# A change to a kernel

A Trainium2 kernel in Tile. Each change is traced through the code before it is run; then its result is given, and at the end why.

## The inputs

From the reference program:

~~~python
kernel_name = 'mk_sandwich_d2_jaxref_r8_b8f403'
~~~

The reference program's inputs, by name, type and shape:

~~~text
L0_attn_x: float32 [4, 1024, 128]
L0_attn_W_in: float32 [512, 128]
L0_attn_conv_w: float32 [256, 1, 3]
L0_attn_conv_b: float32 [256]
L0_attn_W_xproj: float32 [40, 256]
L0_attn_W_dt: float32 [256, 8]
L0_attn_b_dt: float32 [256]
L0_attn_A_log: float32 [256, 16]
L0_attn_D: float32 [256]
L0_attn_W_out: float32 [128, 256]
L0_ffn_gate_w: float32 [8, 128]
L0_ffn_W1: float32 [8, 128, 512]
L0_ffn_b1: float32 [8, 512]
L0_ffn_W2: float32 [8, 512, 128]
L0_ffn_b2: float32 [8, 128]
L0_ffn_sW1: float32 [128, 512]
L0_ffn_sb1: float32 [512]
L0_ffn_sW2: float32 [512, 128]
L0_ffn_sb2: float32 [128]
L1_attn_Wq: float32 [128, 512]
L1_attn_Wkv: float32 [128, 1024]
L1_attn_Wout: float32 [512, 128]
L1_attn_lambda_q1: float32 [32]
L1_attn_lambda_k1: float32 [32]
L1_attn_lambda_q2: float32 [32]
L1_attn_lambda_k2: float32 [32]
L1_attn_gamma: float32 [64]
L1_ffn_ln1_w: float32 [128]
L1_ffn_ln1_b: float32 [128]
L1_ffn_ln2_w: float32 [128]
L1_ffn_ln2_b: float32 [128]
L1_ffn_smha_sim: float32 [128, 8]
L1_ffn_smha_gates: float32 [8]
L1_ffn_q_proj: float32 [8, 128, 128]
L1_ffn_k_proj: float32 [8, 128, 128]
L1_ffn_v_proj: float32 [8, 128, 128]
L1_ffn_o_proj: float32 [8, 128, 128]
L1_ffn_moe_sim: float32 [128, 8]
L1_ffn_moe_gates: float32 [8]
L1_ffn_w1: float32 [8, 128, 128]
L1_ffn_w2: float32 [8, 128, 128]
~~~

## The kernel

This version passes the check below.

~~~python
import math
from contextlib import ExitStack
import concourse.bass as bass
import concourse.tile as tile
from concourse import mybir
from concourse._compat import with_exitstack
from concourse.masks import make_causal_mask, make_identity
F32 = mybir.dt.float32
AF = mybir.ActivationFunctionType
ALU = mybir.AluOpType
AX = mybir.AxisListType
PSUM = bass.MemoryType.PSUM
DRAM = bass.MemoryType.DRAM
P = 128
B, T, C = 4, 1024, 128
NB = T // P
HALF = 512
LN_EPS = 1e-5
NS, DTR, DE = 16, 8, 256
NPROJ = DTR + 2 * NS
E, FF = 8, 512
NK = FF // P
H, HD = 8, 32
LAMBDA_INIT = 0.8 - 0.6 * math.exp(-0.3 * 1)
RMS_EPS = 1e-8
V_CW, V_CB, V_BDT, V_D, V_A = 0, 3, 4, 5, 6
NV = V_A + NS
def bc(ap, shape):
    return ap.unsqueeze(len(shape) - 1).to_broadcast(shape)
@with_exitstack
def model_kernel(ctx: ExitStack, tc: tile.TileContext, a: dict, out: bass.AP, phases: int = 4):
    nc = tc.nc
    const = ctx.enter_context(tc.tile_pool(name="const", bufs=1))
    small = ctx.enter_context(tc.tile_pool(name="small", bufs=3))
    x_d = a["x"].rearrange("b (n p) c -> b p n c", p=P)
    out_d = out.rearrange("b (n p) c -> b p n c", p=P)
    xs = [const.tile([P, NB, C], F32, name=f"x{b}") for b in range(B)]
    nc.sync.dma_start(xs[0], x_d[0])
    wa = tc.alloc_tile_pool(name="wa", bufs=1, side="right")
    def load(pool, name, shape, src, eng):
        t = pool.tile(shape, F32, name=name)
        eng.dma_start(t, src)
        return t
    vec = load(wa, "vec", [P, 2, NV], a["vec"].rearrange("(h p) v -> p h v", p=P), nc.scalar)
    w_in = load(wa, "w_in", [P, 2 * DE * 1], a["w_in"][:, 0 : 2 * DE], nc.scalar)
    w_x = load(wa, "w_x", [P, 2, NPROJ], a["w_x"].rearrange("(h p) r -> p h r", p=P), nc.scalar)
    w_dt = load(wa, "w_dt", [DTR, DE], a["w_dt"], nc.scalar)
    w_o = load(wa, "w_o", [P, 2, C], a["w_o"].rearrange("(h p) c -> p h c", p=P), nc.scalar)
    for b in range(1, B):
        nc.sync.dma_start(xs[b], x_d[b])
    gate_w = load(wa, "gate_w", [P, E], a["gate_w"], nc.sync)
    b1 = load(wa, "b1", [P, (E + 1) * NK], a["b1"], nc.sync)
    b2 = load(wa, "b2", [E + 1, C], a["b2"], nc.sync)
    w1 = wa.tile([P, E + 1, FF], F32, name="w1")
    w2 = wa.tile([P, E + 1, NK, C], F32, name="w2")
    nc.sync.dma_start(w1[:, 0:E, :], a["w1"].rearrange("e c f -> c e f"))
    nc.sync.dma_start(w1[:, E, :], a["sw1"])
    nc.sync.dma_start(w2[:, 0:E, :, :], a["w2"].rearrange("e (k p) c -> p e k c", p=P))
    nc.sync.dma_start(w2[:, E, :, :], a["sw2"].rearrange("(k p) c -> p k c", p=P))
    ident = const.tile([P, P], F32, name="ident")
    make_identity(nc, ident)
    eps = const.tile([P, 1], F32, name="eps")
    nc.vector.memset(eps, LN_EPS)
    before = const.tile([P, E, E], F32, name="before")
    nc.vector.memset(before, 0.0)
    for e in range(1, E):
        nc.vector.memset(before[:, e, 0:e], 1.0)
    sel = const.tile([E + 1, E, P], F32, name="sel")
    nc.vector.tensor_copy(sel, bc(ident[0 : E + 1, 0:E], [E + 1, E, P]))
    def ln_stats(src, n):
        st = small.tile([P, NB, 6], F32, name="ln_st")
        mv = small.tile([P, NB, 2], F32, name="ln_mv")
        for i in range(n):
            nc.vector.bn_stats(st[:, i, :], src[:, i, :])
            nc.vector.bn_aggr(mv[:, i, :], st[:, i, :])
        sd = small.tile([P, NB], F32, name="ln_sd")
        nc.scalar.activation(sd[:, 0:n], mv[:, 0:n, 1], AF.Sqrt, bias=eps)
        rs = small.tile([P, NB], F32, name="ln_rs")
        nc.vector.reciprocal(rs[:, 0:n], sd[:, 0:n])
        return mv, rs
    def layernorm(dst, src, n):
        mv, rs = ln_stats(src, n)
        for i in range(n):
            nc.vector.tensor_scalar(
                dst[:, i, :], src[:, i, :], mv[:, i, 0:1], rs[:, i : i + 1], ALU.subtract, ALU.mult
            )
    def add_layernorm(dst, src, n, pool):
        y = pool.tile([P, n, C], F32, name="ln_y")
        layernorm(y, src, n)
        nc.vector.tensor_tensor(dst, dst, y, ALU.add)
    def transpose_blocks(dst, src, n, pool, tag):
        for g in range(0, n, 4):
            ps = pool.tile([P, HALF], F32, name="tr_ps", tag=tag)
            m = min(4, n - g)
            for i in range(m):
                nc.tensor.transpose(ps[:, i * P : (i + 1) * P], src[:, g + i, :], ident)
            nc.scalar.copy(dst[:, g * P : (g + m) * P], ps[:, 0 : m * P])
    def top2(dst, v, n, pool):
        shape = [P, n, E, E]
        other = v.unsqueeze(2).to_broadcast(shape)
        own = v.unsqueeze(3).to_broadcast(shape)
        gt = pool.tile(shape, F32, name="t2_gt")
        eq = pool.tile(shape, F32, name="t2_eq")
        nc.vector.tensor_tensor(gt, other, own, ALU.is_gt)
        nc.vector.tensor_tensor(eq, other, own, ALU.is_equal)
        nc.vector.tensor_tensor(eq, eq, before.unsqueeze(1).to_broadcast(shape), ALU.mult)
        nc.vector.tensor_tensor(gt, gt, eq, ALU.add)
        rank = pool.tile([P, n, E], F32, name="t2_rank")
        nc.vector.tensor_reduce(rank, gt, AX.X, ALU.add)
        nc.vector.tensor_single_scalar(dst, rank, 2.0, ALU.is_lt)
    def normalized(dst, w, n, pool):
        s = pool.tile([P, n], F32, name="nm_s")
        nc.vector.tensor_reduce(s, w, AX.X, ALU.add)
        r = pool.tile([P, n], F32, name="nm_r")
        nc.vector.reciprocal(r, s)
        nc.vector.tensor_tensor(dst, w, bc(r, [P, n, E]), ALU.mult)
    with ExitStack() as ph:
        p1 = ph.enter_context(tc.tile_pool(name="m1", bufs=1))
        p2 = ph.enter_context(tc.tile_pool(name="m2", bufs=2))
        ps = ph.enter_context(tc.tile_pool(name="m_ps", bufs=4, space=PSUM))
        ps_y = ph.enter_context(tc.tile_pool(name="m_psy", bufs=1, space=PSUM))
        dr = ph.enter_context(tc.tile_pool(name="m_dram", bufs=2, space=DRAM))
        neg_a = wa.tile([P, 2, NS], F32, name="neg_a")
        nc.scalar.activation(neg_a, vec[:, :, V_A : V_A + NS], AF.Exp)
        nc.vector.tensor_scalar_mul(neg_a, neg_a, -1.0)
        for b in range(B):
            xn = p1.tile([P, NB, C], F32, name="m_xn")
            layernorm(xn, xs[b], NB)
            xnT = p1.tile([P, T], F32, name="m_xnT")
            transpose_blocks(xnT, xn, NB, ps, "mps")
            u = p1.tile([P, 2, T + 2], F32, name="m_u")
            nc.gpsimd.memset(u[:, :, 0:1], 0.0)
            nc.gpsimd.memset(u[:, :, T + 1 : T + 2], 0.0)
            zs = p2.tile([P, 2, T], F32, name="m_zs")
            for j in range(4):
                for h in range(2):
                    cols = slice(h * HALF, (h + 1) * HALF)
                    pp = ps.tile([P, HALF], F32, name="m_pp", tag="mps")
                    nc.tensor.matmul(pp, w_in[:, j * P : (j + 1) * P], xnT[:, cols], start=True, stop=True)
                    if j < 2:
                        nc.vector.tensor_copy(u[:, j, 1 + h * HALF : 1 + (h + 1) * HALF], pp)
                    else:
                        nc.scalar.activation(zs[:, j - 2, cols], pp, AF.Silu)
            uc = p2.tile([P, 2, T], F32, name="m_uc")
            for j in range(2):
                cv = p2.tile([P, T], F32, name="m_cv", tag="m_tmp")
                nc.vector.tensor_scalar_mul(cv, u[:, j, 0:T], vec[:, j, V_CW : V_CW + 1])
                for k in range(1, 3):
                    nc.vector.scalar_tensor_tensor(
                        cv, u[:, j, k : k + T], vec[:, j, V_CW + k : V_CW + k + 1], cv, ALU.mult, ALU.add
                    )
                nc.scalar.activation(uc[:, j, :], cv, AF.Silu, bias=vec[:, j, V_CB : V_CB + 1])
            proj = p1.tile([NPROJ, T], F32, name="m_proj")
            for h in range(2):
                cols = slice(h * HALF, (h + 1) * HALF)
                pp = ps.tile([P, HALF], F32, name="m_pp", tag="mps")
                for j in range(2):
                    nc.tensor.matmul(pp[0:NPROJ, :], w_x[:, j, :], uc[:, j, cols], start=j == 0, stop=j == 1)
                nc.scalar.copy(proj[:, cols], pp[0:NPROJ, :])
            bc_d = dr.tile([NPROJ, T], F32, name="m_bcd")
            nc.sync.dma_start(bc_d, proj)
            delta = p2.tile([P, 2, T], F32, name="m_delta")
            du = p2.tile([P, 2, T], F32, name="m_du")
            for j in range(2):
                ex = p2.tile([P, T], F32, name="m_ex", tag="m_tmp")
                lg = p2.tile([P, T], F32, name="m_lg", tag="m_lg", bufs=1)
                bdt = vec[:, j, V_BDT : V_BDT + 1]
                for h in range(2):
                    cols = slice(h * HALF, (h + 1) * HALF)
                    pp = ps.tile([P, HALF], F32, name="m_pp", tag="mps")
                    nc.tensor.matmul(pp, w_dt[:, j * P : (j + 1) * P], proj[0:DTR, cols], start=True, stop=True)
                    nc.scalar.activation(ex[:, cols], pp, AF.Abs, bias=bdt)
                    nc.vector.tensor_scalar(delta[:, j, cols], pp, bdt, 0.0, ALU.add, ALU.max)
                nc.scalar.activation(ex, ex, AF.Exp, scale=-1.0)
                nc.scalar.activation(lg, ex, AF.Ln, bias=1.0)
                nc.vector.tensor_tensor(delta[:, j, :], delta[:, j, :], lg, ALU.add)
                nc.vector.tensor_scalar(lg, ex, 1.0, -1.0, ALU.add, ALU.add)
                nc.vector.tensor_tensor(ex, ex, lg, ALU.subtract)
                nc.vector.tensor_tensor(delta[:, j, :], delta[:, j, :], ex, ALU.add)
                nc.vector.tensor_tensor(du[:, j, :], delta[:, j, :], uc[:, j, :], ALU.mult)
            y_ps = [ps_y.tile([P, T], F32, name=f"m_y{j}") for j in range(2)]
            for n in range(NS):
                bt = p2.tile([P, T], F32, name="m_bt")
                nc.sync.dma_start(bt, bc_d[DTR + n, :].partition_broadcast(P))
                ct = p2.tile([P, T], F32, name="m_ct")
                nc.sync.dma_start(ct, bc_d[DTR + NS + n, :].partition_broadcast(P))
                for j in range(2):
                    da = p2.tile([P, T], F32, name="m_da")
                    nc.scalar.activation(da, delta[:, j, :], AF.Exp, scale=neg_a[:, j, n : n + 1])
                    hb = p2.tile([P, T], F32, name="m_hb")
                    nc.vector.tensor_tensor(hb, du[:, j, :], bt, ALU.mult)
                    hh = p2.tile([P, T], F32, name="m_hh")
                    nc.vector.tensor_tensor_scan(hh, da, hb, 0.0, ALU.mult, ALU.add)
                    nc.vector.tensor_tensor(hb, hh, ct, ALU.mult)
                    for h in range(2):
                        cols = slice(h * HALF, (h + 1) * HALF)
                        nc.tensor.matmul(y_ps[j][:, cols], ident, hb[:, cols], start=n == 0, stop=n == NS - 1)
            y = uc
            for j in range(2):
                nc.vector.scalar_tensor_tensor(
                    y[:, j, :], uc[:, j, :], vec[:, j, V_D : V_D + 1], y_ps[j], ALU.mult, ALU.add
                )
                nc.vector.tensor_tensor(y[:, j, :], y[:, j, :], zs[:, j, :], ALU.mult)
            for g in range(2):
                po = ps.tile([P, 4, C], F32, name="m_po", tag="mps")
                for i in range(4):
                    t0 = (g * 4 + i) * P
                    for j in range(2):
                        nc.tensor.matmul(po[:, i, :], y[:, j, t0 : t0 + P], w_o[:, j, :], start=j == 0, stop=j == 1)
                add_layernorm(xs[b][:, g * 4 : g * 4 + 4, :], po, 4, small)
    wb = ctx.enter_context(tc.tile_pool(name="wb", bufs=1, reuse_waits="tile"))
    w_q = load(wb, "w_q", [P, 2 * H * HD], a["w_q"], nc.sync)
    w_kv = load(wb, "w_kv", [P, 4 * H * HD], a["w_kv"], nc.sync)
    w_out = load(wb, "w_out", [P, 4, C], a["w_out"].rearrange("(k p) c -> p k c", p=P), nc.sync)
    lams = load(wb, "lams", [P, 4, HD], a["lams"].partition_broadcast(P).rearrange("p (k d) -> p k d", k=4), nc.sync)
    gam = load(wb, "gam", [P, 1], a["gam"].unsqueeze(1), nc.sync)
    lnw = load(wb, "lnw", [P, 4, C], a["lnw"].partition_broadcast(P).rearrange("p (k d) -> p k d", k=4), nc.sync)
    sims = load(wb, "sims", [P, 2 * E], a["sims"], nc.sync)
    gates = load(wb, "gates", [P, 2 * E], a["gates"].partition_broadcast(P), nc.sync)
    ew = {}
    for nm in ("q_proj", "k_proj", "v_proj", "o_proj", "e_w1", "e_w2"):
        ew[nm] = load(wb, nm, [P, E, P], a[nm].rearrange("e c h -> c e h"), nc.sync)
    def expert_bcast(combT, e, cols, pool, tag):
        k = combT.shape[0]
        bp = pool.tile([P, HALF], F32, name="eb_ps", tag=tag)
        nc.tensor.matmul(bp, sel[0:k, e, :], combT[:, cols], start=True, stop=True)
        return bp
    def comb_transpose(dst, src, k, pool, tag):
        for g in range(2):
            tp = pool.tile([P, HALF], F32, name="ct_ps", tag=tag)
            for i in range(4):
                nc.tensor.transpose(tp[0:k, i * P : (i + 1) * P], src[:, g * 4 + i, :], ident)
            nc.scalar.copy(dst[:, g * HALF : (g + 1) * HALF], tp[0:k, :])
    with ExitStack() as ph:
        p1 = ph.enter_context(tc.tile_pool(name="f1", bufs=1))
        p2 = ph.enter_context(tc.tile_pool(name="f2", bufs=2))
        p3 = ph.enter_context(tc.tile_pool(name="f3", bufs=3))
        ps_h = ph.enter_context(tc.tile_pool(name="f_psh", bufs=3, space=PSUM))
        ps_b = ph.enter_context(tc.tile_pool(name="f_psb", bufs=2, space=PSUM))
        ps_y = ph.enter_context(tc.tile_pool(name="f_psy", bufs=2, space=PSUM))
        ps_t = ph.enter_context(tc.tile_pool(name="f_pst", bufs=1, space=PSUM))
        for b in range(B if phases > 1 else 0):
            xn = p2.tile([P, NB, C], F32, name="f_xn")
            layernorm(xn, xs[b], NB)
            xnT = p2.tile([P, T], F32, name="f_xnT")
            transpose_blocks(xnT, xn, NB, ps_t, "fpt")
            lg = ps_t.tile([P, NB, E], F32, name="f_lg", tag="fpt")
            for i in range(NB):
                nc.tensor.matmul(lg[:, i, :], xnT[:, i * P : (i + 1) * P], gate_w, start=True, stop=True)
            mx = p1.tile([P, NB], F32, name="f_mx")
            nc.vector.tensor_reduce(mx, lg, AX.X, ALU.max)
            pr = p1.tile([P, NB, E], F32, name="f_pr")
            nc.vector.tensor_tensor(pr, lg, bc(mx, [P, NB, E]), ALU.subtract)
            nc.scalar.activation(pr, pr, AF.Exp)
            s2 = p1.tile([P, NB, E], F32, name="f_s2")
            top2(s2, pr, NB, p1)
            nc.vector.tensor_tensor(pr, pr, s2, ALU.mult)
            comb = p1.tile([P, NB, E + 1], F32, name="f_comb")
            nc.vector.memset(comb[:, :, E : E + 1], 1.0)
            normalized(comb[:, :, 0:E], pr, NB, p1)
            combT = p2.tile([E + 1, T], F32, name="f_combT")
            comb_transpose(combT, comb, E + 1, ps_t, "fpt")
            for h in range(2):
                cols = slice(h * HALF, (h + 1) * HALF)
                yp = ps_y.tile([P, HALF], F32, name="f_yp")
                nc.tensor.matmul(yp, b2, combT[:, cols], start=True, stop=False)
                def up(e):
                    ht = p3.tile([P, NK, HALF], F32, name="f_ht")
                    for k in range(NK):
                        hp = ps_h.tile([P, HALF], F32, name="f_hp")
                        nc.tensor.matmul(hp, w1[:, e, k * P : (k + 1) * P], xnT[:, cols], start=True, stop=True)
                        i = e * NK + k
                        nc.scalar.activation(ht[:, k, :], hp, AF.Gelu, bias=b1[:, i : i + 1])
                    if e < E:
                        bp = expert_bcast(combT, e, cols, ps_b, "fpb")
                        nc.vector.tensor_tensor(ht, ht, bp.unsqueeze(1).to_broadcast([P, NK, HALF]), ALU.mult)
                    return ht
                ht = up(0)
                for e in range(E + 1):
                    nxt = up(e + 1) if e < E else None
                    for k in range(NK):
                        nc.tensor.matmul(
                            yp, w2[:, e, k, :], ht[:, k, :], start=False, stop=e == E and k == NK - 1
                        )
                    ht = nxt
                yT = p2.tile([P, 4, P], F32, name="f_yT")
                nc.vector.tensor_copy(yT.rearrange("p a c -> p (a c)"), yp)
                tp = ps_t.tile([P, 4, C], F32, name="f_tp", tag="fpt")
                for i in range(4):
                    nc.tensor.transpose(tp[:, i, :], yT[:, i, :], ident)
                add_layernorm(xs[b][:, h * 4 : h * 4 + 4, :], tp, 4, small)
    wa.release()
    with ExitStack() as ph:
        p1 = ph.enter_context(tc.tile_pool(name="d1", bufs=1))
        p2 = ph.enter_context(tc.tile_pool(name="d2", bufs=2))
        ps_s = ph.enter_context(tc.tile_pool(name="d_pss", bufs=3, space=PSUM))
        ps_t = ph.enter_context(tc.tile_pool(name="d_pst", bufs=1, space=PSUM))
        ps_v = ph.enter_context(tc.tile_pool(name="d_psv", bufs=1, space=PSUM))
        lm = p1.tile([P, 2, HD], F32, name="d_lm")
        nc.vector.tensor_tensor(lm, lams[:, 0:4:2, :], lams[:, 1:4:2, :], ALU.mult)
        le = p1.tile([P, 2], F32, name="d_le")
        nc.vector.tensor_reduce(le, lm, AX.X, ALU.add)
        nc.scalar.activation(le, le, AF.Exp)
        nlam = p1.tile([P, 1], F32, name="d_nlam")
        nc.vector.tensor_tensor(nlam, le[:, 1:2], le[:, 0:1], ALU.subtract)
        nc.vector.tensor_scalar_add(nlam, nlam, -LAMBDA_INIT)
        rows = p1.tile([P, 4], F32, name="d_rows")
        nc.vector.memset(rows, 0.0)
        for r in range(4):
            nc.vector.memset(rows[r * HD : (r + 1) * HD, r : r + 1], 1.0)
        for k in range(4):
            nc.vector.tensor_scalar(w_out[:, k, :], w_out[:, k, :], gam, 1.0 - LAMBDA_INIT, ALU.mult, ALU.mult)
        for b in range(B if phases > 2 else 0):
            xn = p1.tile([P, NB, C], F32, name="d_xn")
            layernorm(xn, xs[b], NB)
            xnT = p1.tile([P, T], F32, name="d_xnT")
            transpose_blocks(xnT, xn, NB, ps_v, "dpv")
            qT = p1.tile([P, 4, T], F32, name="d_qT")
            kT = p1.tile([P, 4, T], F32, name="d_kT")
            for j in range(4):
                for h in range(2):
                    cols = slice(h * HALF, (h + 1) * HALF)
                    for dst, w, sc in ((qT, w_q, HD**-0.5), (kT, w_kv, 1.0)):
                        pp = ps_v.tile([P, HALF], F32, name="d_pp", tag="dpv")
                        nc.tensor.matmul(pp, w[:, j * P : (j + 1) * P], xnT[:, cols], start=True, stop=True)
                        nc.vector.tensor_scalar_mul(dst[:, j, cols], pp, sc)
            v = p1.tile([P, NB, 2 * H * HD], F32, name="d_v")
            for i in range(NB):
                pp = ps_v.tile([P, HALF], F32, name="d_pp", tag="dpv")
                nc.tensor.matmul(pp, xnT[:, i * P : (i + 1) * P], w_kv[:, 2 * H * HD :], start=True, stop=True)
                nc.scalar.copy(v[:, i, :], pp)
            oT = p1.tile([P, 4, T], F32, name="d_oT")
            r12 = p1.tile([P, NB, H, 2], F32, name="d_r12")
            def head_queries(h):
                qz = []
                for s in range(2):
                    j, r = (2 * h + s) // 4, (2 * h + s) % 4
                    t = p2.tile([P, T], F32, name="d_qz", bufs=4)
                    nc.scalar.mul(t, qT[:, j, :], rows[:, r : r + 1])
                    qz.append(t)
                return qz
            def scores(h, qb, qz):
                pe, se = [], small.tile([P, 2], F32, name="d_se", bufs=6)
                for s in range(2):
                    sp = ps_s.tile([P, T], F32, name="d_sp")
                    for c in range(2):
                        cols = slice(c * HALF, (c + 1) * HALF)
                        nc.tensor.matmul(
                            sp[:, cols],
                            qz[s][:, qb * P : (qb + 1) * P],
                            kT[:, h // 2, cols],
                            start=True,
                            stop=True,
                        )
                    m = small.tile([P, 1], F32, name="d_m", bufs=6)
                    nc.vector.tensor_reduce(m, sp, AX.X, ALU.max, negate=True)
                    pt = p2.tile([P, T], F32, name=f"d_pt{s}", tag=f"d_pt{s}", bufs=3 - s)
                    nc.scalar.activation(pt, sp, AF.Exp, bias=m, accum_out=se[:, s : s + 1])
                    pe.append(pt)
                rr = r12[:, qb, h, :]
                nc.vector.reciprocal(rr, se)
                cf = small.tile([P, 1], F32, name="d_cf", bufs=6)
                nc.vector.tensor_scalar(cf, rr[:, 1:2], se[:, 0:1], nlam, ALU.mult, ALU.mult)
                nc.vector.scalar_tensor_tensor(pe[0], pe[1], cf, pe[0], ALU.mult, ALU.add)
                return pe[0]
            def values(h, qb, pw, wT):
                qi = qb % 4
                for c in range(2):
                    tp = ps_t.tile([P, 4, P], F32, name="d_tp")
                    for i in range(4):
                        kb = c * 4 + i
                        nc.tensor.transpose(tp[:, i, :], pw[:, kb * P : (kb + 1) * P], ident)
                    nc.scalar.copy(wT[:, c * 4 : c * 4 + 4, qi * P : (qi + 1) * P], tp)
                if qi < 3:
                    return
                o0 = h % 2 * 64
                op = ps_v.tile([P, HALF], F32, name="d_op", tag="dpv")
                for kb in range(NB):
                    nc.tensor.matmul(
                        op[o0 : o0 + 64, :],
                        v[:, kb, h * 64 : (h + 1) * 64],
                        wT[:, kb, :],
                        start=kb == 0,
                        stop=kb == NB - 1,
                    )
                q0 = (qb - 3) * P
                nc.vector.tensor_copy(oT[o0 : o0 + 64, h // 2, q0 : q0 + HALF], op[o0 : o0 + 64, :])
            wait, wT = None, None
            for h in range(H):
                qz = head_queries(h)
                for qb in range(NB):
                    pw = scores(h, qb, qz)
                    if wait is not None:
                        values(*wait)
                    if qb % 4 == 0:
                        wT = p2.tile([P, NB, HALF], F32, name="d_wT")
                    wait = (h, qb, pw, wT)
            values(*wait)
            at = qT.rearrange("p j t -> p (j t)").rearrange("p (n h d) -> p n h d", h=H, d=2 * HD)
            ss = p1.tile([P, NB, H], F32, name="d_ss")
            for i in range(NB):
                tp = ps_v.tile([P, H, 2 * HD], F32, name="d_tp2", tag="dpv")
                for j in range(4):
                    nc.tensor.transpose(tp[:, 2 * j : 2 * j + 2, :].rearrange("p a c -> p (a c)"), oT[:, j, i * P : (i + 1) * P], ident)
                nc.vector.tensor_tensor(at[:, i, :, :], tp, bc(r12[:, i, :, 0], [P, H, 2 * HD]), ALU.mult)
                sq = p2.tile([P, H, 2 * HD], F32, name="d_sq", tag="d_pt1")
                nc.scalar.activation(sq, at[:, i, :, :], AF.Square)
                nc.vector.tensor_reduce(ss[:, i, :], sq, AX.X, ALU.add)
            nc.scalar.activation(ss, ss, AF.Sqrt, scale=1.0 / (2 * HD))
            nc.vector.tensor_scalar_add(ss, ss, RMS_EPS)
            rn = p1.tile([P, NB, H], F32, name="d_rn")
            nc.vector.reciprocal(rn, ss)
            aT = oT
            for i in range(NB):
                nc.vector.tensor_tensor(at[:, i, :, :], at[:, i, :, :], bc(rn[:, i, :], [P, H, 2 * HD]), ALU.mult)
                tp = ps_v.tile([P, 4, P], F32, name="d_tp3", tag="dpv")
                for j in range(4):
                    nc.tensor.transpose(tp[:, j, :], at[:, i, 2 * j : 2 * j + 2, :].rearrange("p a c -> p (a c)"), ident)
                nc.scalar.copy(aT[:, :, i * P : (i + 1) * P], tp)
            for g in range(2):
                po = ps_v.tile([P, 4, C], F32, name="d_po", tag="dpv")
                for i in range(4):
                    t0 = (g * 4 + i) * P
                    for j in range(4):
                        nc.tensor.matmul(po[:, i, :], aT[:, j, t0 : t0 + P], w_out[:, j, :], start=j == 0, stop=j == 3)
                add_layernorm(xs[b][:, g * 4 : g * 4 + 4, :], po, 4, small)
    with ExitStack() as ph:
        p1 = ph.enter_context(tc.tile_pool(name="r1", bufs=1))
        p2 = ph.enter_context(tc.tile_pool(name="r2", bufs=2))
        ps = ph.enter_context(tc.tile_pool(name="r_ps", bufs=4, space=PSUM))
        ps_2 = ph.enter_context(tc.tile_pool(name="r_ps2", bufs=2, space=PSUM))
        causal = p1.tile([P, P], F32, name="causal")
        make_causal_mask(nc, causal, mask_val=-3.0e38)
        ones = p1.tile([P, P], F32, name="ones")
        nc.vector.memset(ones, 1.0)
        sq = p1.tile([P, 2 * E], F32, name="r_sq")
        nc.vector.tensor_tensor(sq, sims, sims, ALU.mult)
        cs = ps.tile([P, 2 * E], F32, name="r_cs", tag="rps")
        nc.tensor.matmul(cs, ones, sq, start=True, stop=True)
        nc.scalar.activation(sq, cs, AF.Sqrt)
        nc.vector.tensor_scalar_max(sq, sq, 1e-12)
        rq = p1.tile([P, 2 * E], F32, name="r_rq")
        nc.vector.reciprocal(rq, sq)
        simn = p1.tile([P, 2 * E], F32, name="r_simn")
        nc.vector.tensor_tensor(simn, sims, rq, ALU.mult)
        nc.scalar.activation(gates, gates, AF.Sigmoid)
        def affine(t, k):
            for o, op in ((0, ALU.mult), (1, ALU.add)):
                w = lnw[:, k + o, :].unsqueeze(1).to_broadcast([P, NB, C])
                nc.vector.tensor_tensor(t, t, w, op)
        def gating(rw, nT, n, k):
            sq = p2.tile([P, NB, C], F32, name="g_sq", tag="r_big")
            nc.scalar.activation(sq, n, AF.Square)
            nn = p1.tile([P, NB], F32, name="g_nn")
            nc.vector.tensor_reduce(nn, sq, AX.X, ALU.add)
            nc.scalar.activation(nn, nn, AF.Sqrt)
            nc.vector.tensor_scalar_max(nn, nn, 1e-12)
            rn = p1.tile([P, NB], F32, name="g_rn")
            nc.vector.reciprocal(rn, nn)
            lp = ps.tile([P, NB, E], F32, name="g_lp", tag="rps")
            for i in range(NB):
                nc.tensor.matmul(lp[:, i, :], nT[:, i * P : (i + 1) * P], simn[:, k * E : (k + 1) * E], start=True, stop=True)
            l = p1.tile([P, NB, E], F32, name="g_l")
            nc.vector.tensor_tensor(l, lp, bc(rn, [P, NB, E]), ALU.mult)
            nc.vector.tensor_tensor(l, l, gates[:, k * E : (k + 1) * E].unsqueeze(1).to_broadcast([P, NB, E]), ALU.subtract)
            on = p1.tile([P, NB, E], F32, name="g_on")
            nc.vector.tensor_single_scalar(on, l, 0.0, ALU.is_gt)
            no = p1.tile([P, NB], F32, name="g_no")
            nc.vector.tensor_reduce(no, on, AX.X, ALU.max)
            nc.vector.tensor_single_scalar(no, no, 0.0, ALU.is_equal)
            t2 = p1.tile([P, NB, E], F32, name="g_t2")
            top2(t2, l, NB, p1)
            nc.vector.tensor_tensor(t2, t2, bc(no, [P, NB, E]), ALU.mult)
            nc.vector.tensor_tensor(on, on, t2, ALU.max)
            nc.vector.tensor_scalar_max(l, l, 0.0)
            nc.scalar.activation(l, l, AF.Exp)
            nc.vector.tensor_tensor(l, l, on, ALU.mult)
            normalized(rw, l, NB, p1)
        SC = P**-0.5
        for b in range(B if phases > 3 else 0):
            xin = p1.tile([P, NB, C], F32, name="r_xin", bufs=2)
            layernorm(xin, xs[b], NB)
            n1 = p1.tile([P, NB, C], F32, name="r_n", bufs=2)
            layernorm(n1, xin, NB)
            affine(n1, 0)
            nT = p1.tile([P, T], F32, name="r_nT", bufs=2)
            transpose_blocks(nT, n1, NB, ps, "rps")
            rw = p1.tile([P, NB, E], F32, name="r_rw", bufs=2)
            gating(rw, nT, n1, 0)
            def scaled_T(dst, src, i):
                sc = p2.tile([P, E, C], F32, name="r_sc", tag="r_big")
                nc.vector.tensor_tensor(
                    sc, src.unsqueeze(1).to_broadcast([P, E, C]), bc(rw[:, i, :], [P, E, C]), ALU.mult
                )
                tp = ps_2.tile([P, E, P], F32, name="r_tp", tag="rps2")
                for e in range(E):
                    nc.tensor.transpose(tp[:, e, :], sc[:, e, :], ident)
                nc.scalar.copy(dst, tp)
            nsT = p1.tile([P, E, T], F32, name="r_nsT")
            for i in range(NB):
                scaled_T(nsT[:, :, i * P : (i + 1) * P], n1[:, i, :], i)
            qkv = {}
            for nm in ("q_proj", "k_proj", "v_proj"):
                t = p1.tile([P, T], F32, name=f"r_{nm}")
                for h in range(2):
                    cols = slice(h * HALF, (h + 1) * HALF)
                    pp = ps.tile([P, HALF], F32, name="r_pp", tag="rps")
                    for e in range(E):
                        nc.tensor.matmul(pp, ew[nm][:, e, :], nsT[:, e, cols], start=e == 0, stop=e == E - 1)
                    nc.vector.tensor_copy(t[:, cols], pp)
                qkv[nm] = t
            q, k = qkv["q_proj"], qkv["k_proj"]
            v = p1.tile([P, NB * P], F32, name="r_v", bufs=2)
            transpose_blocks(v, qkv["v_proj"].rearrange("p (n c) -> p n c", c=P), NB, ps, "rps")
            hs = p1.tile([P, NB, C], F32, name="r_hs", bufs=2)
            for qb in range(NB):
                nk = (qb + 1) * P
                sp = ps_2.tile([P, T], F32, name="r_sp", tag="rps2")
                for c in range(0, nk, HALF):
                    cols = slice(c, min(c + HALF, nk))
                    nc.tensor.matmul(sp[:, cols], q[:, qb * P : nk], k[:, cols], start=True, stop=True)
                nc.vector.tensor_tensor(sp[:, qb * P : nk], sp[:, qb * P : nk], causal, ALU.add)
                m = small.tile([P, 1], F32, name="r_m")
                nc.vector.tensor_reduce(m, sp[:, 0:nk], AX.X, ALU.max)
                nc.vector.tensor_scalar_mul(m, m, -SC)
                pt = p2.tile([P, T], F32, name="r_pt")
                se = small.tile([P, 1], F32, name="r_se")
                nc.scalar.activation(pt[:, 0:nk], sp[:, 0:nk], AF.Exp, bias=m, scale=SC, accum_out=se)
                ri = small.tile([P, 1], F32, name="r_ri")
                nc.vector.reciprocal(ri, se)
                tp = ps_2.tile([P, T], F32, name="r_tp", tag="rps2")
                for kb in range(qb + 1):
                    nc.tensor.transpose(tp[:, kb * P : (kb + 1) * P], pt[:, kb * P : (kb + 1) * P], ident)
                pT = p2.tile([P, T], F32, name="r_pT")
                nc.scalar.copy(pT[:, 0:nk], tp[:, 0:nk])
                op = ps.tile([P, P], F32, name="r_op", tag="rps")
                for kb in range(qb + 1):
                    kc = slice(kb * P, (kb + 1) * P)
                    nc.tensor.matmul(op, pT[:, kc], v[:, kc], start=kb == 0, stop=kb == qb)
                at = p2.tile([P, P], F32, name="r_at")
                nc.vector.tensor_scalar_mul(at, op, ri)
                asT = p2.tile([P, E, P], F32, name="r_asT")
                scaled_T(asT, at, qb)
                po = ps.tile([P, C], F32, name="r_po", tag="rps")
                for e in range(E):
                    nc.tensor.matmul(po, asT[:, e, :], ew["o_proj"][:, e, :], start=e == 0, stop=e == E - 1)
                nc.vector.tensor_tensor(hs[:, qb, :], po, xin[:, qb, :], ALU.add)
            n2 = p1.tile([P, NB, C], F32, name="r_n", bufs=2)
            layernorm(n2, hs, NB)
            affine(n2, 2)
            nT = p1.tile([P, T], F32, name="r_nT", bufs=2)
            transpose_blocks(nT, n2, NB, ps, "rps")
            rw2 = p1.tile([P, NB, E], F32, name="r_rw2", bufs=2)
            gating(rw2, nT, n2, 1)
            rT = p1.tile([E, T], F32, name="r_rT", bufs=2)
            comb_transpose(rT, rw2, E, ps, "rps")
            for h in range(2):
                cols = slice(h * HALF, (h + 1) * HALF)
                yp = ps_2.tile([P, HALF], F32, name="r_yp", tag="rps2")
                def up(e):
                    ip = ps.tile([P, HALF], F32, name="r_ip", tag="rps")
                    nc.tensor.matmul(ip, ew["e_w1"][:, e, :], nT[:, cols], start=True, stop=True)
                    it = p2.tile([P, HALF], F32, name="r_it", bufs=3)
                    nc.scalar.activation(it, ip, AF.Gelu)
                    bp = expert_bcast(rT, e, cols, ps, "rps")
                    nc.vector.tensor_tensor(it, it, bp, ALU.mult)
                    return it
                it = up(0)
                for e in range(E):
                    nxt = up(e + 1) if e < E - 1 else None
                    nc.tensor.matmul(yp, ew["e_w2"][:, e, :], it, start=e == 0, stop=e == E - 1)
                    it = nxt
                yT = p2.tile([P, 4, P], F32, name="r_yT")
                nc.vector.tensor_copy(yT.rearrange("p a c -> p (a c)"), yp)
                tp = ps.tile([P, 4, C], F32, name="r_tp2", tag="rps")
                for i in range(4):
                    nc.tensor.transpose(tp[:, i, :], yT[:, i, :], ident)
                blk = slice(h * 4, h * 4 + 4)
                nc.vector.tensor_tensor(hs[:, blk, :], hs[:, blk, :], tp, ALU.add)
                add_layernorm(xs[b][:, blk, :], hs[:, blk, :], 4, small)
                nc.sync.dma_start(out_d[b, :, blk, :], xs[b][:, blk, :])
        if phases < 4:
            for b in range(B):
                nc.sync.dma_start(out_d[b], xs[b])
def kernel(**inputs):
    import numpy as np
    import concourse.bacc as bacc
    from concourse.bass_utils import run_bass_kernel_spmd as run
    def L0(n):
        return np.asarray(inputs["L0_" + n])
    def L1(n):
        return np.asarray(inputs["L1_" + n])
    w_x = L0("attn_W_xproj")
    nb = 2 * NS
    arrays = {
        "x": L0("attn_x"),
        "w_in": L0("attn_W_in").T,
        "vec": np.concatenate(
            [
                L0("attn_conv_w")[:, 0, :],
                L0("attn_conv_b")[:, None],
                L0("attn_b_dt")[:, None],
                L0("attn_D")[:, None],
                L0("attn_A_log"),
            ],
            axis=1,
        ),
        "w_x": np.concatenate([w_x[nb:], w_x[:nb]], axis=0).T,
        "w_dt": L0("attn_W_dt").T,
        "w_o": L0("attn_W_out").T,
        "gate_w": L0("ffn_gate_w").T,
        "w1": L0("ffn_W1"),
        "sw1": L0("ffn_sW1"),
        "b1": np.concatenate([L0("ffn_b1"), L0("ffn_sb1")[None]], axis=0).reshape(-1, P).T,
        "w2": L0("ffn_W2"),
        "sw2": L0("ffn_sW2"),
        "b2": np.concatenate([L0("ffn_b2"), L0("ffn_sb2")[None]], axis=0),
        "w_q": L1("attn_Wq"),
        "w_kv": L1("attn_Wkv"),
        "w_out": L1("attn_Wout"),
        "lams": np.concatenate([L1("attn_lambda_" + n) for n in ("q1", "k1", "q2", "k2")]),
        "gam": np.concatenate([L1("attn_gamma")] * 2),
        "lnw": np.concatenate([L1("ffn_" + n) for n in ("ln1_w", "ln1_b", "ln2_w", "ln2_b")]),
        "sims": np.concatenate([L1("ffn_smha_sim"), L1("ffn_moe_sim")], axis=1),
        "gates": np.concatenate([L1("ffn_smha_gates"), L1("ffn_moe_gates")]),
        "q_proj": L1("ffn_q_proj"),
        "k_proj": L1("ffn_k_proj"),
        "v_proj": L1("ffn_v_proj"),
        "o_proj": L1("ffn_o_proj"),
        "e_w1": L1("ffn_w1"),
        "e_w2": L1("ffn_w2"),
    }
    arrays = {n: np.ascontiguousarray(v) for n, v in arrays.items()}
    nc = bacc.Bacc("TRN2", target_bir_lowering=False, num_devices=1)
    args = {
        n: nc.dram_tensor(f"in_{n}_dram", v.shape, mybir.dt.from_np(v.dtype), kind="ExternalInput").ap()
        for n, v in arrays.items()
    }
    res = nc.dram_tensor("out_dram", (B, T, C), F32, kind="ExternalOutput").ap()
    with tile.TileContext(nc) as tc:
        model_kernel(tc, args, res)
    r = run(nc, [{f"in_{n}_dram": v for n, v in arrays.items()}], core_ids=[0])
    return r.results[0]["out_dram"]
~~~

## The check

Each version is built for the chip and then run in the instruction-level simulator with its race detector on. The run must end, and the outputs must be finite and agree with the reference within bounds. A version can fail by a data race, a semaphore race, a deadlock, NaN or inf, wrong values, a read of memory that it has not written, or a refusal by the build. The simulator fills memory that was never written with NaN and refuses most reads of bytes that still belong to an earlier tile. Tile gives a tile its slot at its first write; tiles of one tag take their slots in the order in which the code first writes them, while other ready work may be reordered; a deadlock over slots is found when the kernel is built. The race detector takes semaphore waits and drains, with what follows from them, as order. Queue order serves between TensorE's matmuls and transposes, except in the row-tile case below; on another engine it does not order a compute instruction's write after an earlier compute instruction's read, whatever the distance. It also counts as data races, when nothing orders them, two engines on one PSUM bank and 32-partition quadrant, reads included; two matmuls from different row tiles of one tiling mode into one bank and quadrant; and two Pool instructions in which different Q7 cores both read or both write the same 16 partitions, the cores being counted from each operand's start partition. A wait on an engine's compute instruction covers its earlier compute instructions. Most reads of SBUF or PSUM bytes last written under another tensor's name are refused, padding included.

## Change 1, to the kernel above

~~~diff
--- before.py
+++ after.py
@@ -477,7 +477,7 @@
             nc.vector.tensor_tensor(l, l, on, ALU.mult)
             normalized(rw, l, NB, p1)
         SC = P**-0.5
-        for b in range(B if phases > 3 else 0):
+        def batch(b):
             xin = p1.tile([P, NB, C], F32, name="r_xin", bufs=2)
             layernorm(xin, xs[b], NB)
             n1 = p1.tile([P, NB, C], F32, name="r_n", bufs=2)
@@ -487,6 +487,7 @@
             transpose_blocks(nT, n1, NB, ps, "rps")
             rw = p1.tile([P, NB, E], F32, name="r_rw", bufs=2)
             gating(rw, nT, n1, 0)
+            yield
             def scaled_T(dst, src, i):
                 sc = p2.tile([P, E, C], F32, name="r_sc", tag="r_big")
                 nc.vector.tensor_tensor(
@@ -499,9 +500,11 @@
             nsT = p1.tile([P, E, T], F32, name="r_nsT")
             for i in range(NB):
                 scaled_T(nsT[:, :, i * P : (i + 1) * P], n1[:, i, :], i)
+                if i % 4 == 3:
+                    yield
             qkv = {}
             for nm in ("q_proj", "k_proj", "v_proj"):
-                t = p1.tile([P, T], F32, name=f"r_{nm}")
+                t = p1.tile([P, T], F32, name=f"r_{nm}", bufs=1 if nm == "v_proj" else 2)
                 for h in range(2):
                     cols = slice(h * HALF, (h + 1) * HALF)
                     pp = ps.tile([P, HALF], F32, name="r_pp", tag="rps")
@@ -509,10 +512,11 @@
                         nc.tensor.matmul(pp, ew[nm][:, e, :], nsT[:, e, cols], start=e == 0, stop=e == E - 1)
                     nc.vector.tensor_copy(t[:, cols], pp)
                 qkv[nm] = t
+                yield
             q, k = qkv["q_proj"], qkv["k_proj"]
             v = p1.tile([P, NB * P], F32, name="r_v", bufs=2)
             transpose_blocks(v, qkv["v_proj"].rearrange("p (n c) -> p n c", c=P), NB, ps, "rps")
-            hs = p1.tile([P, NB, C], F32, name="r_hs", bufs=2)
+            hs = xin
             for qb in range(NB):
                 nk = (qb + 1) * P
                 sp = ps_2.tile([P, T], F32, name="r_sp", tag="rps2")
@@ -545,6 +549,7 @@
                 for e in range(E):
                     nc.tensor.matmul(po, asT[:, e, :], ew["o_proj"][:, e, :], start=e == 0, stop=e == E - 1)
                 nc.vector.tensor_tensor(hs[:, qb, :], po, xin[:, qb, :], ALU.add)
+                yield
             n2 = p1.tile([P, NB, C], F32, name="r_n", bufs=2)
             layernorm(n2, hs, NB)
             affine(n2, 2)
@@ -554,6 +559,7 @@
             gating(rw2, nT, n2, 1)
             rT = p1.tile([E, T], F32, name="r_rT", bufs=2)
             comb_transpose(rT, rw2, E, ps, "rps")
+            yield
             for h in range(2):
                 cols = slice(h * HALF, (h + 1) * HALF)
                 yp = ps_2.tile([P, HALF], F32, name="r_yp", tag="rps2")
@@ -570,6 +576,8 @@
                     nxt = up(e + 1) if e < E - 1 else None
                     nc.tensor.matmul(yp, ew["e_w2"][:, e, :], it, start=e == 0, stop=e == E - 1)
                     it = nxt
+                    if e % 4 == 3:
+                        yield
                 yT = p2.tile([P, 4, P], F32, name="r_yT")
                 nc.vector.tensor_copy(yT.rearrange("p a c -> p (a c)"), yp)
                 tp = ps.tile([P, 4, C], F32, name="r_tp2", tag="rps")
@@ -579,6 +587,17 @@
                 nc.vector.tensor_tensor(hs[:, blk, :], hs[:, blk, :], tp, ALU.add)
                 add_layernorm(xs[b][:, blk, :], hs[:, blk, :], 4, small)
                 nc.sync.dma_start(out_d[b, :, blk, :], xs[b][:, blk, :])
+        AHEAD = 9
+        live, b = [], 0
+        last = B if phases > 3 else 0
+        while live or b < last:
+            if b < last and (not live or live[-1][1] >= AHEAD):
+                live.append([batch(b), 0])
+                b += 1
+            for g in list(live):
+                g[1] += 1
+                if next(g[0], g) is g:
+                    live.remove(g)
         if phases < 4:
             for b in range(B):
                 nc.sync.dma_start(out_d[b], xs[b])
~~~

### Trace

**Step 1. The diff, hunk by hunk.**
- The batch loop becomes a generator `def batch(b):`, which reuses the tags of pools `r1`, `r2`, `r_ps`, `r_ps2` and `small`.
- A `yield` follows `gating(rw, nT, n1, 0)`.
- A `yield` follows `scaled_T` at i = 3 and i = 7.
- `r_q_proj` and `r_k_proj` go to `bufs=2`, `r_v_proj` stays at 1; a `yield` follows each projection.
- `hs = xin` replaces the tile `r_hs` (bufs=2).
- A `yield` ends each of the 8 `qb` trips.
- A `yield` follows `comb_transpose`.
- A `yield` follows e = 3 and e = 7 in each of the two expert loops.
- A driver with `AHEAD = 9` steps the live generators in turn.

**Step 2. Segments of one batch.** The yields number 1 + 2 + 3 + 8 + 1 + 4 = 19, so a batch has 20 segments.
- Segment 1: `xin`, `n1`, `nT`, gating.
- Segments 2 and 3: `nsT`.
- Segments 4 to 6: q, k, v projections.
- Segments 7 to 14: qb = 0 to 7.
- Segment 15: `n2`, gating, `rT`.
- Segments 16 and 17: h = 0 experts.
- Segment 18: the h = 0 tail, then h = 1 up to e = 3.
- Segment 19: h = 1, e = 4 to 7.
- Segment 20: the h = 1 tail, from `yT` to the output DMA.

The call `next(g[0], g) is g` yields None on an ordinary step and g when exhausted, so removal happens on the step that runs segment 20.

**Step 3. The driver by hand.** Trip 1 appends batch 0 and runs its segment 1. After trip 9 its count is 9. Trip 10 finds `live[-1][1] >= AHEAD`, appends batch 1, and runs b0 segment 10, then b1 segment 1. After trip 18, b0's count is 18 and b1's is 9. Trip 19 therefore appends batch 2 while b0 is still live, and emits b0 segment 19, b1 segment 10, b2 segment 1. Trip 20 emits b0 segment 20 first, then b1 segment 11 and b2 segment 2. So three batches are live in trips 19 and 20, and b2's segment 1 precedes b0's segment 20 in code order. Trip 28 repeats the pattern with b3 and b1.

**Step 4. Does `hs = xin` keep values right?** The line `nc.vector.tensor_tensor(hs[:, qb, :], po, xin[:, qb, :], ALU.add)` now works in place on exactly the same elements. `xin`'s other reader is `layernorm(n1, xin, NB)`, earlier in the same batch, and no block is read as input after its sum is written. The values stand. What changes is the lifetime: b's `xin` now lives until segment 20, where `hs[:, blk, :]` for h = 1 is added to `tp` and normalised.

**Step 5. Is there a slot for b2's `xin`?** The line is `xin = p1.tile([P, NB, C], F32, name="r_xin", bufs=2)`. At trip 19 the two slots belong to b0 and b1. A slot returns only after all of a tile's accessors. For b0 these include, in segment 20:
- `nc.vector.tensor_tensor(hs[:, blk, :], hs[:, blk, :], tp, ALU.add)`,
- the `bn_stats` and `tensor_scalar` that `add_layernorm(xs[b][:, blk, :], hs[:, blk, :], 4, small)` issues.

Batch 1's `xin` lives longer still. So the first write of b2's `xin` must wait for b0's segment 20. That alone is not a cycle, since other ready work may move ahead. The question is whether segment 20 can run before it.

**Step 6. Can b0's segment 20 overtake b2's segment 1?** Take the tags they share.

Tag `rps`: b2's segment 1 calls `transpose_blocks(nT, n1, NB, ps, "rps")` and gating's `g_lp` with `tag="rps"`. Their first writes are TensorE instructions that read `n1` or `nT`, which come from b2's `xin`. Segment 20 of b0 needs `tp = ps.tile([P, 4, C], F32, name="r_tp2", tag="rps")`, first written by its transposes one trip later. Tiles of one tag are first written in code order, so `r_tp2` stands behind b2's `tr_ps` tiles. Those wait for `n1`, that for `xin`, that for b0's release, and the release waits for the `hs` add that reads `r_tp2`. The cycle closes.

Tag `ln_st` in `small` gives a second cycle. In b2's segment 1, `layernorm(n1, xin, NB)` first writes its `ln_st` by `bn_stats` from `xin`. The `ln_st` of b0's segment 20 comes after it in that tag, and b0's `xin` is released only after that `bn_stats`. `bufs=3` does not help, because the holdup is the order within the tag, not the number of slots.

**Step 7. Did an earlier trip already stall?** Up to trip 18 only two batches are live.
- `r_xin`: b0 and b1 fill two slots.
- `r_n`: the order is b0 n1, b1 n1, b0 n2 (trip 15). b0's n1 was last read in segment 3, so a slot is free.
- `r_nT`: b0's second takes the slot of its first, whose last reader was segment 1's gating; b1's sits in the other.
- `r_nsT` (one buffer): b1 writes it in trip 11, and b0's last reader is segment 6.
- `r_rw`: two batches, two slots.
- `rps2`: b0's `yp` is held from segment 16 into segment 18, while b1 writes `r_sp` and `r_tp` in turn. Each is emptied by ScalarE before the next needs a slot, so the one remaining slot from the free pool serves.
- `r_it`: at most two tiles are in use, both b0's, against 3 buffers.

None of these makes a cycle, so trip 19 is the first.

**Step 8. Space and orders.** Removing `r_hs` frees 2 × 4 KiB per partition and the second q and k buffers add 2 × 4 KiB, so SBUF growth is zero. PSUM pools are unchanged at 4 + 4 banks. Operands keep their engines and memories, and semaphores come from the framework. No race is introduced by the text: different batches own different tiles, and the reuse of a slot is ordered by its release. Closures such as `scaled_T` and `up` bind their own generator's `rw`, `cols` and `nT`, so nothing is read from another batch.

**Step 9. Weighing.** One fault was found and it is certain on every schedule: a third batch asks for `r_xin` while b0 still needs its own, and b0's remaining work queues behind that batch in tags `rps` and `ln_st`. The merger of `hs` into `xin` lengthens the lifetime, and `AHEAD = 9` against 20 segments admits the third batch two trips too early. Slot cycles are met when the kernel is built, before any value exists. The forecast is that the build reports a deadlock over slots.

Verdict before the run: it deadlocks (chance of passing: 4 in 100).

### Result

The version deadlocked.

~~~text
DeadlockException: Deadlock detected!
Tile r_xin_15962 (needed by I-15985, InstTensorScalarPtr from kernel.py::84) is waiting for a slot of tag 'r_xin' (without tag= or offset=, a tile's tag is its name) of pool 'r1' (bufs=2); all of that tag's slots are held by r_xin_14530, r_xin_15006.
If the tiles on a line above must be live at the same time, raise bufs= for their tag or give some of them another tag.
  line 659, in kernel: with tile.TileContext(nc) as tc:
~~~

## Trying a fix

Steps 5 and 6 found this fault. The message's `r_xin_15962` is the third batch's `xin`, and holders `r_xin_14530` and `r_xin_15006` fill `bufs=2` of pool `r1`. `AHEAD = 9` starts that batch at trip 19, before the oldest batch's segment 20; ten trips between starts keep only two live.

~~~diff
--- before.py
+++ after.py
@@ -588,5 +588,5 @@
                 add_layernorm(xs[b][:, blk, :], hs[:, blk, :], 4, small)
                 nc.sync.dma_start(out_d[b, :, blk, :], xs[b][:, blk, :])
-        AHEAD = 9
+        AHEAD = 10
         live, b = [], 0
         last = B if phases > 3 else 0
~~~

Batches now start at trips 1, 11, 21 and 31, while they end at trips 20, 30, 40 and 50. Every third `xin` therefore follows the releasing batch's last reader in code order. Recounted at the new offset, `r_q_proj` and `r_k_proj` need two slots in trip 14, `r_rw` two, `r_nsT` one, and `rps2` holds one `yp` beside one short-lived tile. No buffer is added. The remaining risk is a fault that the build stopped short of. Chance of passing: 93 in 100.

The patched version passed the check.

The run confirms that ten trips between starts remove the deadlock and bring no other fault in the check; the patched version was not run on a chip. It cures the fault and gives up one trip of overlap between neighbouring batches, and the three-batch overlap. The forecast's "need two slots in trip 14" is false: batch 0's segment 14 precedes batch 1's segment 4, and `r_k_proj` follows in trip 15, so one slot each suffices in code order.

## Why change 1 failed

The deciding rule comes from the checker's description: tiles of one tag are first written in code order, so a tile that waits for a slot must not stand, in a shared tag, ahead of the work that frees that slot. Before the change the batches were issued one after another, and `r_hs` was a separate tile, so `xin` ended with the `qb` loop.

On a chip. The build stops while the instructions are being ordered, so no program exists and nothing reaches a chip.

The trace in hindsight. Steps 3, 5 and 6 decide it and hold. The message confirms the tag, its two holders and a `layernorm` write as the waiter; it does not print which later tags close the cycle. Step 9's "two trips too early" fits trip 21, where the patched version starts the third batch and only two are live. The order alone needs one trip: a start at trip 20 would still issue batch 0's segment 20 before batch 2's segment 1, and would close no cycle.

To carry over. When a loop of batches is interleaved by a driver, count the tiles in use at each trip against the `bufs` of every tag whose tile lives across a `yield`, especially one whose lifetime the same change lengthens by reusing it as an accumulator. Then check whether the releasing segment comes later in code order than the new batch's tiles of a shared tag.
